# A change to a kernel

A Trainium2 kernel in raw Bass. Each change is traced through the code before it is run; then its result is given, and at the end why.

## The inputs

From the reference program:

~~~python
kernel_name = 'mk_decoder_postln_d2_seqx_r4_80c7e3'
~~~

The reference program's inputs, by name, type and shape:

~~~text
x: float32 [8, 256, 256]
ctx_1024: float32 [8, 120, 256]
L0_attn_kernel: float32 [3, 16, 256, 64]
L0_attn_WO: float32 [1, 1024, 256]
L0_xattn_Wq: float32 [256, 256]
L0_xattn_bq: float32 [256]
L0_xattn_Wk: float32 [256, 256]
L0_xattn_bk: float32 [256]
L0_xattn_Wv: float32 [256, 256]
L0_xattn_bv: float32 [256]
L0_xattn_Wo: float32 [256, 256]
L0_xattn_bo: float32 [256]
L0_ffn_w_gate: float32 [1024, 256]
L0_ffn_w_up: float32 [1024, 256]
L0_ffn_w_down: float32 [256, 1024]
L1_attn_ln1_g: float32 [256]
L1_attn_ln1_b: float32 [256]
L1_attn_ln2_g: float32 [256]
L1_attn_ln2_b: float32 [256]
L1_attn_Wq: float32 [256, 256]
L1_attn_bq: float32 [256]
L1_attn_Wk: float32 [256, 256]
L1_attn_bk: float32 [256]
L1_attn_Wv: float32 [256, 256]
L1_attn_bv: float32 [256]
L1_attn_Wi: float32 [256, 1]
L1_attn_bi: float32 [1]
L1_attn_Wf: float32 [256, 1]
L1_attn_bf: float32 [1]
L1_attn_Wo: float32 [256, 256]
L1_attn_bo: float32 [256]
L1_attn_W1: float32 [256, 768]
L1_attn_b1: float32 [768]
L1_attn_W2: float32 [768, 256]
L1_attn_b2: float32 [256]
L1_xattn_Wq: float32 [256, 256]
L1_xattn_bq: float32 [256]
L1_xattn_Wk1: float32 [256, 256]
L1_xattn_bk1: float32 [256]
L1_xattn_Wk2: float32 [256, 256]
L1_xattn_bk2: float32 [256]
L1_xattn_Wv1: float32 [256, 256]
L1_xattn_bv1: float32 [256]
L1_xattn_Wv2: float32 [256, 256]
L1_xattn_bv2: float32 [256]
L1_xattn_Wo: float32 [256, 256]
L1_xattn_bo: float32 [256]
L1_xattn_g0: float32 [256]
L1_xattn_beta0: float32 [256]
L1_xattn_g1: float32 [256]
L1_xattn_beta1: float32 [256]
L1_ffn_cn_w1: float32 [256, 256]
L1_ffn_cn_b1: float32 [256]
L1_ffn_cn_w2: float32 [256, 128]
L1_ffn_cn_b2: float32 [128]
L1_ffn_cn_w3: float32 [128, 64]
L1_ffn_cn_b3: float32 [64]
L1_ffn_cn_w4: float32 [64, 1]
L1_ffn_cn_b4: float32 [1]
L1_ffn_gc_w1: float32 [256, 128]
L1_ffn_gc_b1: float32 [128]
L1_ffn_gc_w2: float32 [128, 64]
L1_ffn_gc_b2: float32 [64]
L1_ffn_gc_w3: float32 [64, 1]
L1_ffn_gc_b3: float32 [1]
L1_ffn_adaptive_range: float32 [1]
~~~

## The kernel

This version passes the check below. Parts that the changes do not touch are left out, as marked.

~~~python
from contextlib import ExitStack
import concourse.bass as bass
from concourse import mybir
ALU = mybir.AluOpType
ACT = mybir.ActivationFunctionType
AX = mybir.AxisListType
F32 = mybir.dt.float32
BF16 = mybir.dt.bfloat16
P = 128
EPS = 1e-5
MAGIC = 12582912.0
COL_NAMES = ["L0_xattn_bq", "L0_xattn_bk", "L1_attn_ln1_g", "L1_attn_ln1_b", "L1_attn_ln2_g",
# ... lines 13 to 19 left out
    def __init__(self, sem, per, before=0, stride=1):
        self.sem, self.per, self.before, self.stride = sem, per, before, stride
    def rises(self, k):
        return self.before + self.stride * (k - 1) + 1
def first_pass(it):
    return isinstance(it, int) and it == 0
def wait(engine, signal, it, k):
    if signal.rises(k) > 0:
        engine.wait_ge(signal.sem, it * signal.per + signal.rises(k))
# ... lines 29 to 31 left out
def decoder(nc, I, out):
    x, ctx_in = I["x"], I["ctx_1024"]
    B, S, D = x.shape
# ... lines 35 to 37 left out
    KD = D // P
    NB = 2
    NI = B // NB
    T = NB * S // P
    TS = S // P
    N = NB * S
    J = H * DH0 // P
# ... lines 45 to 49 left out
    G3 = I["L1_ffn_cn_w3"].shape[1]
    CYCLES = 3
    NC = NB * M
    W0 = 1.0 / (DH0 * DH0 * H)
    with ExitStack() as es:
        def sb(name, shape, dt=F32):
            return es.enter_context(nc.sbuf_tensor(name, shape, dt))
        def signal(name, per=1):
            return Signal(es.enter_context(nc.semaphore(name)), per)
# ... lines 59 to 65 left out
        def bank(n):
            return PS[:, n, :]
# ... lines 68 to 79 left out
        def view(room, first, parts, shape, dt=F32):
            n = 1
            for d in shape:
                n *= d
            words = n if dt == F32 else n // 2
            flat = room[0:parts, first:first + words]
            flat = flat if dt == F32 else flat.bitcast(dt)
            names = ["abcde"[i] for i in range(len(shape))]
            return flat.rearrange("p (%s) -> p %s" % (" ".join(names), " ".join(names)),
                                  **dict(zip(names[1:], shape[1:])))
        wq0 = sb("wq0", [P, KD, H * DH0])
        wk0 = sb("wk0", [P, KD, H * DH0])
        wv0 = sb("wv0", [P, KD, H * DH0])
        wo0 = sb("wo0", [P, J, D])
# ... lines 94 to 103 left out
        n_w1 = view(late, 7168, P, [KD, D])
        n_w2 = view(late, 7680, P, [KD, G2])
        g_w1 = view(late, 7936, P, [KD, G2])
# ... lines 107 to 112 left out
        col, first = {}, 0
# ... lines 114 to 130 left out
        w_sum = sb("w_sum", [P, 3])
# ... lines 132 to 144 stand in the diff
        k0 = sb("k0", [P, 2, NB, 2, S])
# ... lines 146 to 150 left out
        o0t = view(work, 8192, P, [J, N])
# ... lines 152 to 210 left out
        e1 = view(work, 0, M, [2, HP, 2, S])
# ... lines 212 to 219 stand in the diff
        cpl = sb("cpl", [P, T])
        ncpl = sb("ncpl", [P, T])
# ... lines 222 to 233 stand in the diff
                                               "cols", "rows")}
# ... lines 235 to 238 left out
        small_ready = signal("small_ready")
# ... lines 240 to 245 left out
        w_rounded = signal("w_rounded")
# ... lines 247 to 254 stand in the diff
        rstd_ready, shift_ready = signals("rstd_ready", NORMS, NB), signals("shift_ready", NORMS, NB)
# ... lines 256 to 259 left out
        q0_done, k0_done = signal("q0_done", J), signal("k0_done", J)
        q0_kept, k0_kept = signal("q0_kept", J), signal("k0_kept", J)
        U0 = J * NB
# ... lines 263 to 266 left out
        av0_done, o0_kept = signal("av0_done", U0), signal("o0_kept", J)
        y0_done = signal("y0_done", TS)
# ... lines 269 to 303 left out
        GX = NB * KD
        q1_done, q1_kept = signal("q1_done", NB), signal("q1_kept", NB)
        s1_done, m1_done, p1_done = (signal(n, GX * HC) for n in ("s1_done", "m1_done", "p1_done"))
        i1_done, v1p_done, av1_done = (signal(n, 2 * GX) for n in ("i1_done", "v1p_done", "av1_done"))
# ... lines 308 to 311 left out
        x4b_done, z1g_done = signal("x4b_done"), signal("z1g_done", TS)
# ... lines 313 to 348 left out
                sp.dma_start(wo0[e * DH0:(e + 1) * DH0, :, :], wo[e]).then_inc(got["o0"].sem, 16)
# ... lines 350 to 378 left out
        def _(pe):
# ... lines 380 to 399 left out
            def project_rows(it, lhs, weight, kc, width, t, n):
                for k in range(kc):
                    mm = pe.matmul(bank(n)[:, (t % 2) * width:(t % 2 + 1) * width], lhs[:, k, t * P:(t + 1) * P],
                                   weight[:, k, :], start=(k == 0), stop=(k == kc - 1))
                return mm
# ... lines 405 to 434 left out
            def values0(it):
                if first_pass(it):
                    pe.wait_ge(got["v0"].sem, 16 * KD)
                for n in range(2 * T):
                    t, h = n // 2, n % 2
                    if n % (2 * TS) == 0:
                        wait(pe, kept["xa"], it, t // TS + 1)
# ... lines 442 to 459 stand in the diff
                wait(pe, k0_kept, it, j + 1)
# ... lines 461 to 476 left out
            def weigh0(it, u):
# ... lines 478 to 480 left out
                if b == 0:
                    wait(pe, o0_kept, it, j)
                for tt in range(TS):
                    for hh in range(2):
                        mm = pe.matmul(bank(6)[hh * DH0:(hh + 1) * DH0, b * S:(b + 1) * S],
# ... lines 486 to 499 stand in the diff
                    pe.wait_ge(prep_kept.sem, 4)
# ... lines 501 to 505 left out
            def context_feature_major(n, weight, src, done):
# ... lines 507 to 510 left out
                mm.then_inc(done.sem, 1)
            def context_token_major(n, weight, src, done):
# ... lines 513 to 516 left out
                mm.then_inc(done.sem, 1)
# ... lines 518 to 586 left out
            def down(it, t):
# ... lines 588 to 628 left out
            def mlp1(it, u):
                b, c0 = u // (C1 // 2), 2 * (u % (C1 // 2))
# ... lines 631 to 657 left out
            def weigh_1(it, m):
# ... lines 659 to 666 left out
                mm.then_inc(av1_done.sem, 1)
# ... lines 668 to 674 left out
            def out_1(it, b):
# ... lines 676 to 682 stand in the diff
                    else:
                        wait(pe, st_done, it, NB * (r - 1) + b + 1)
                    turn(it, "c%d" % r, xs["5"] if r == 0 else state[:, (r - 1) % 2], b)
                for b in range(NB):
                    wait(pe, kept["c%d" % r], it, b + 1)
# ... lines 688 to 693 stand in the diff
                        mm = pe.matmul(bank(4 + b)[:, 0:S], n_w2[:, k, :], h1[:, k, b * S:(b + 1) * S],
                                       start=(k == 0), stop=(k == KD - 1))
                    mm.then_inc(hh2_done.sem, 1)
                if r == 0:
                    global_net_2(it)
                for b in range(NB):
                    wait(pe, hh2_kept, it, NB * r + b + 1)
                    pe.matmul(bank(4 + b)[0:G3, S:2 * S], n_w3[:, :], h2[:, b * S:(b + 1) * S], start=True, stop=True
                              ).then_inc(hh3_done.sem, 1)
                if r == 0:
                    global_net_3(it)
                for b in range(NB):
                    wait(pe, hh3_kept, it, NB * r + b + 1)
                    for ts in range(TS):
                        t = TS * b + ts
                        mm = pe.matmul(bank(4 + b)[:, ts:ts + 1], h3[:, t * P:(t + 1) * P], n_w4[:, :], start=True, stop=True)
                    mm.then_inc(tf_done.sem, 1)
# ... lines 711 to 715 left out
            def global_net_2(it):
                wait(pe, gg1_kept, it, 1)
                pe.matmul(bank(6)[0:G3, NB:2 * NB], g_w2[:, :], gh1[:, :], start=True, stop=True).then_inc(gg2_done.sem, 1)
# ... lines 719 to 723 left out
            def start0(it):
                wait(pe, x_in, it, 16)
                for b in range(NB):
# ... lines 727 to 740 stand in the diff
                        if first_pass(it):
# ... lines 742 to 749 left out
                    if u == 8:
# ... lines 751 to 757 stand in the diff
                for n in range(UX + 1):
# ... lines 759 to 779 left out
            def layer1(it):
# ... lines 781 to 801 left out
                wait(pe, o1_kept, it, GX - 1)
                turn_normed(it, "z0", xs["z0"], 0)
                weigh_1(it, 2 * GX - 1)
                out_1(it, 0)
# ... lines 806 to 813 stand in the diff
                queries_1(it, b)
            def context_rest(it):
                for kv in range(2):
                    context1(it, kv)
                for kv in range(2):
                    context1_values(it, kv)
# ... lines 820 to 825 stand in the diff
            pe.wait_ge(got["x1"].sem, 16 * 2)
            pe.wait_ge(got["ffn1"].sem, 16 * 7)
            pe.wait_ge(small_ready.sem, N_SMALL)
            with pe.Fori(1, NI) as it:
# ... lines 830 to 844 stand in the diff
                                            scale=scale[:, c:c + 1], bias=bias[:, c:c + 1])
                op.then_inc(kept[name].sem, 1)
            def keep_queries(it, b, n, dst, bias, done, signal_kept):
                wait(act, done, it, b + 1)
# ... lines 849 to 852 left out
            def apply_norm(it, name, src, dst, b):
                wait(act, shift_ready[name], it, b + 1)
                for t in range(TS * b, TS * b + TS):
                    op = act.activation(dst[:, t, :], src(t), ACT.Identity, scale=rstd[:, t:t + 1], bias=nshift[:, t:t + 1])
                op.then_inc(normed[name].sem, 1)
            def of_res(t):
                return res[:, t, :]
            def keep_cross_weights():
                for i, n in enumerate(xw_names):
                    act.wait_ge(prep_turned.sem, i + 1)
                    act.copy(x0w[n][:, :, :].rearrange("p k d -> p (k d)"), bank(7)).then_inc(prep_kept.sem, 1)
            def keep_ffn_weights():
                for i, (n, w) in enumerate((("gate", wg16), ("up", wu16), ("down", wd16))):
                    for g in range(2):
                        u = 2 * i + g
                        act.wait_ge(prep16_turned.sem, u + 1)
                        dst = w[:, g, :] if n != "down" else w[:, 4 * g:4 * g + 4, :].rearrange("p k d -> p (k d)")
                        act.copy(dst, bank16(7)).then_inc(prep16_kept.sem, 1)
            def keep_q0(it, j):
                wait(act, q0_done, it, j + 1)
                act.mul(q0[:, j % 2, :], bank(0), W0).then_inc(q0_kept.sem, 1)
# ... lines 874 to 881 left out
            def keep_e0t(it, u):
                wait(act, t0_done, it, 2 * u + 2)
                act.copy(e0t[:, u % 2, 1, :, :].rearrange("p a b -> p (a b)"), bank(5)).then_inc(t0_kept_a.sem, 1)
            def keep_o0(it, j):
                wait(act, av0_done, it, NB * (j + 1))
                act.copy(o0t[:, j, :], bank(6)).then_inc(o0_kept.sem, 1)
# ... lines 888 to 902 stand in the diff
                    if u >= 2 and u % 2 == 1:
                        keep_o0(it, (u - 2) // 2)
                    if u % 2 == 0 and u // 2 + 1 < J:
# ... lines 906 to 911 stand in the diff
                        wait(act, ctx_turned, it, 1)
                        act.copy(ctxt[:, :, :].rearrange("p k n -> p (k n)"), bank(7)[:, 0:KD * NC]).then_inc(ctx_kept.sem, 1)
                    if u == 14 and first_pass(it):
# ... lines 915 to 922 stand in the diff
                        m = (n - 1) // 2
# ... lines 924 to 936 left out
                def keep_hidden(t):
                    wait(act, hq_turned, it, t + 1)
                    act.copy(hqt[:, t % 2, :, :].rearrange("p c s -> p (c s)"), bank16(4 + t % 2)).then_inc(hq_kept.sem, 1)
                keep_quantized(0)
                for t in range(T):
# ... lines 942 to 951 left out
                    wait(act, hq_turned, it, t - 1)
# ... lines 953 to 958 stand in the diff
            def context_rest(it):
                for kv in range(2):
                    wait(act, k1_done, it, kv + 1)
                    for c in range(KD):
                        op = act.activation(k1[:, kv, c, :], bank(kv)[:, c * NC:(c + 1) * NC], ACT.Identity,
                                            bias=col["L1_xattn_bk%d" % (kv + 1)][:, c:c + 1])
                    op.then_inc(k1_kept.sem, 1)
            def layer1(it):
# ... lines 967 to 976 left out
                for b in range(NB):
# ... lines 978 to 981 left out
                                            bias=bias_t[:, TS * b + tt:TS * b + tt + 1])
# ... lines 983 to 995 stand in the diff
                        wait(act, lm_done, it, u - 1)
# ... lines 997 to 1002 left out
# ... lines 1003 to 1012 stand in the diff
                    if r == 0:
                        wait(act, av1_done, it, m - 1)
# ... lines 1015 to 1019 left out
                    if n == GX // 2 * HC + 9:
                        apply_norm(it, "z0", lambda t: bank(2 + t // 2)[:, (t % 2) * D:(t % 2 + 1) * D], xs["z0"], 0)
# ... lines 1022 to 1030 stand in the diff
                    for b in range(NB):
                        wait(act, hh1_done, it, NB * r + b + 1)
                        for c in range(KD):
                            op = act.activation(h1[:, c, b * S:(b + 1) * S], bank(2 + b)[:, c * S:(c + 1) * S], ACT.Gelu,
                                                bias=col["L1_ffn_cn_b1"][:, c:c + 1])
                        op.then_inc(hh1_kept.sem, 1)
                    if r == 0:
# ... lines 1038 to 1043 stand in the diff
                                       bias=col["L1_ffn_cn_b2"][:, 0:1]).then_inc(hh2_kept.sem, 1)
                    if r == 0:
                        wait(act, gg2_done, it, 1)
                        act.activation(gh2[:, :], bank(6)[0:G3, NB:2 * NB], ACT.Gelu, bias=g_b2[:, 0:1]).then_inc(gg2_kept.sem, 1)
# ... lines 1048 to 1059 left out
            act.dma_start(cols[:, :], I["cols"]).then_inc(got["cols"].sem, 16)
            act.dma_start(n_b3[:, :], I["L1_ffn_cn_b3"].rearrange("(p c) -> p c", c=1)).then_inc(got["cols"].sem, 16)
            act.dma_start(g_b2[:, :], I["L1_ffn_gc_b2"].rearrange("(p c) -> p c", c=1)).then_inc(got["cols"].sem, 16)
            act.dma_start(rows[:, :, :], I["rows"].partition_broadcast(P)).then_inc(got["rows"].sem, 16)
# ... lines 1064 to 1078 stand in the diff
        def _(dve):
            def norm_stats(it, name, src, b):
# ... lines 1081 to 1091 left out
                dve.tensor_scalar(nmean[:, h], mv[:, h, 0], -1.0, None, ALU.mult).then_inc(var_ready[name].sem, 1)
            def norm_summed(it, name, b):
                wait(dve, summed[name], it, b + 1)
                norm_stats(it, name, of(res), b)
            def of(tile):
                return lambda t: tile[:, t, :]
            def halfbank(first, hf):
                return bank(first + hf).rearrange("p (t d) -> p t d", t=2)
            def pair(tile, hf):
                return tile[:, 2 * hf:2 * hf + 2, :]
# ... lines 1102 to 1113 left out
            def round_weight(i, n, step):
                flat = wn[n][:, :, :].rearrange("p a b -> p (a b)")
                if step == 0:
                    dve.wait_ge(w_scaled.sem, 2)
                    dve.tensor_scalar(flat, flat, w_scale[:, i:i + 1], MAGIC, ALU.mult, ALU.add).then_inc(w_rounding.sem, 1)
# ... lines 1119 to 1121 left out
                else:
                    dve.wait_ge(w_rounding.sem, 2 * i + 2)
                    dve.tensor_scalar(wn16[n][:, :], flat, -1.0, None, ALU.max).then_inc(w_rounded.sem, 1)
            def keep_k0(it, j):
                wait(dve, k0_done, it, j + 1)
                for hh in range(2):
                    rows = slice(hh * DH0, (hh + 1) * DH0)
                    op = dve.tensor_copy(k0[rows, j % 2, :, hh, :], bank(1)[rows, :].rearrange("p (b s) -> p b s", b=NB))
                op.then_inc(k0_kept.sem, 1)
# ... lines 1131 to 1139 left out
            def keep_e0t(it, u):
# ... lines 1141 to 1161 stand in the diff
                    if first_pass(it):
                        if 2 <= u < 5:
                            sum_weight(u - 2, ("gate", "up", "down")[u - 2])
# ... lines 1165 to 1180 left out
                    if u == 8:
                        wait(dve, vx_done, it, 1)
                        for b in range(NB):
                            op = dve.tensor_tensor(vxp[:, b, :, ::2, :],
                                                   bank(7)[0:M, b * D:(b + 1) * D].rearrange("p (a e d) -> p a e d", e=2, d=DH),
                                                   row["L0_xattn_bv"][0:M, :].rearrange("p (a e d) -> p a e d", e=2, d=DH), ALU.add)
# ... lines 1187 to 1193 stand in the diff
                    wait(dve, xb_done, it, 1)
                    dve.tensor_tensor(pair(res, b), halfbank(4, b), pair(xb, b), ALU.add).then_inc(summed["2"].sem, 1)
                    norm_summed(it, "2", b)
# ... lines 1197 to 1238 left out
                for t in range(T):
# ... lines 1240 to 1256 left out
                    dve.tensor_scalar(hscale[:, one], hinv[:, one], 127.0, None, ALU.mult).then_inc(h_scale.sem, 1)
# ... lines 1258 to 1263 stand in the diff
                    for t in range(TS * b, TS * b + TS):
                        op = dve.scalar_tensor_tensor(out=res[:, t, :], in0=bank(6 + b)[:, (t % 2) * D:(t % 2 + 1) * D],
                                                      scalar=down_scale[:, t:t + 1], in1=xs["2"][:, t, :],
                                                      op0=ALU.mult, op1=ALU.add)
                    op.then_inc(summed["3"].sem, 1)
# ... lines 1269 to 1273 left out
            def context_rest(it):
                for kv in range(2):
                    wait(dve, v1_done, it, kv + 1)
                    for b in range(NB):
                        op = dve.tensor_tensor(v1[:, kv, b, :], bank(2 + kv)[0:M, b * D:(b + 1) * D],
                                               row["L1_xattn_bv%d" % (kv + 1)][0:M, :], ALU.add)
                    op.then_inc(v1_kept.sem, 1)
            def layer1(it):
                wait(dve, fi_done, it, NB)
                dve.tensor_tensor(z_fi[:, :, :], bank(6)[:, 0:2 * T].rearrange("p (t e) -> p t e", e=2),
                                  bfi[:, :].unsqueeze(1).to_broadcast([P, T, 2]), ALU.add).then_inc(fi_z.sem, 1)
                wait(dve, fi_z, it, 1)
                dve.scalar_tensor_tensor(out=za_fi[:, :, :], in0=z_fi[:, :, :], scalar=-1.0, in1=z_fi[:, :, :],
                                         op0=ALU.mult, op1=ALU.max).then_inc(fi_abs.sem, 1)
# ... lines 1288 to 1340 left out
                def scale_values(m):
# ... lines 1342 to 1346 left out
                    wait(dve, av1_done, it, m - 1)
# ... lines 1348 to 1352 left out
                def keep_o1(g):
                    b, c = g // KD, g % KD
                    wait(dve, av1_done, it, 2 * g + 2)
# ... lines 1356 to 1360 left out
                for n in range(GX * HC):
                    m, par, r = n // HP, n // HP % 2, n % HP
                    wait(dve, s1_done, it, n + 1)
                    if r == 0:
# ... lines 1365 to 1371 stand in the diff
                    if n == GX // 2 * HC + 7:
                        stats_z0(0)
# ... lines 1374 to 1380 stand in the diff
                    wait(dve, out0_done, it, b + 1)
# ... lines 1382 to 1394 stand in the diff
                                      ).then_inc(x5_signed.sem, 1)
                for r in range(CYCLES):
                    if r == 0:
                        wait(dve, kept["c0"], it, NB)
# ... lines 1399 to 1405 left out
                        dve.tensor_scalar(base[:, :], gth[:, :], reach7[:, 0:1], 0.1, ALU.mult, ALU.add)
# ... lines 1407 to 1412 stand in the diff
                        h = slice(TS * b, TS * b + TS)
                        wait(dve, tf_tanh, it, NB * r + b + 1)
                        dve.tensor_scalar(cpl[:, h], tf[:, h], reach3[:, 0:1], base[:, b:b + 1], ALU.mult, ALU.add)
# ... lines 1416 to 1424 left out
                for b in range(NB):
# ... lines 1426 to 1429 left out
                    dve.scalar_tensor_tensor(out=pair(res, b)[:, :, 64:128], in0=start[:, :, 64:128], scalar=-1.0,
                                             in1=final[:, :, 64:128], op0=ALU.mult, op1=ALU.subtract
                                             ).then_inc(summed["out"].sem, 1)
# ... lines 1433 to 1437 left out
            dve.wait_ge(got["cols"].sem, 16 * N_COLS)
            dve.wait_ge(got["rows"].sem, 16 * N_ROWS)
            for dst, src, f in ((half_b4, b4, 0.5), (half_gb3, gb3, 0.5), (reach3, reach, 0.3), (reach7, reach, 0.7),
# ... lines 1441 to 1457 stand in the diff
        def _(pool):
            def pause(k):
                pool.tensor_tensor(pool_pause[:, k % 2:k % 2 + 1], minus_half[:, 0:1], minus_half[:, 0:1], ALU.add)
            def rstd_of(it, name, b):
                h = slice(TS * b, TS * b + TS)
                wait(pool, var_ready[name], it, b + 1)
                pool.tensor_tensor(rstd[:, h], var[:, h], minus_half[:, h], ALU.pow).then_inc(rstd_ready[name].sem, 1)
                wait(pool, rstd_ready[name], it, b + 1)
                pool.tensor_tensor(nshift[:, h], nmean[:, h], rstd[:, h], ALU.mult).then_inc(shift_ready[name].sem, 1)
# ... lines 1467 to 1473 stand in the diff
                    for st in range(TS):
                        for hh in range(2):
# ... lines 1476 to 1481 stand in the diff
                    pause(m)
                    for h in range(HC):
                        op = pool.tensor_scalar(kxm[:, m % 2, h, :], kx[:, c, b * M:(b + 1) * M],
                                                head_mask[:, h:h + 1], 1.0, ALU.mult, ALU.mult)
                    op.then_inc(kxm_done.sem, 1)
                wait(pool, av0_done, it, U0)
                wait(pool, kx_kept, it, 1)
                mask_x(0)
                mask_x(1)
                rstds_of(it, "1")
                wait(pool, normed["1"], it, NB)
                wait(pool, y0_done, it, TS)
                pool.tensor_tensor(xb[:, :, :], xs["1"][:, :, :], row["L0_xattn_bo"][:, :].unsqueeze(1).to_broadcast([P, T, D]),
                                   ALU.add).then_inc(xb_done.sem, 1)
                mask_x(2)
                mask_x(3)
                for n in ("2", "3", "h"):
                    rstds_of(it, n)
            def layer1(it):
# ... lines 1501 to 1516 left out
                pool.tensor_tensor(xb1[:, :, :], xs["4"][:, :, :], row["L1_xattn_beta1"][:, :].unsqueeze(1).to_broadcast([P, T, D]),
                                   ALU.add).then_inc(x4b_done.sem, 1)
                mask_1(2)
                mask_1(3)
                for b in range(NB):
                    rstd_of(it, "z0", b)
                    wait(pool, normed["z0"], it, b + 1)
                    h = slice(TS * b, TS * b + TS)
                    pool.tensor_tensor(aff[:, h, :], xs["z0"][:, h, :],
                                       row["L1_xattn_g0"][:, :].unsqueeze(1).to_broadcast([P, TS, D]), ALU.mult
                                       ).then_inc(z0g_done.sem, 1)
                    wait(pool, z0g_done, it, b + 1)
# ... lines 1529 to 1535 stand in the diff
            pool.memset(upto[:, :], 1.0).then_inc(filled.sem, 1)
# ... lines 1537 to 1560 left out
            pool.wait_ge(const_ready.sem, N_CONST)
# ... lines 1562 to 1569 stand in the diff
        "L1_attn_ln1_g", "L1_attn_ln1_b", "L1_attn_ln2_g", "L1_attn_ln2_b", "L1_attn_Wv", "L1_attn_bv",
# ... lines 1571 to 1598 left out
~~~

## The check

Each version is built for the chip and then run in the instruction-level simulator with its race detector on. The run must end, and the outputs must be finite and agree with the reference within bounds. A version can fail by a data race, a semaphore race, a deadlock, NaN or inf, wrong values, a read of memory that it has not written, or a refusal by the build. The simulator fills memory that was never written with NaN and refuses most reads of bytes that still belong to an earlier tile.

## Change 1, to the kernel above

~~~diff
--- before.py
+++ after.py
@@ -132,13 +132,15 @@
         xa = sb("xa", [P, T, D])
         ctx = sb("ctx", [M, NB, D])
         x3_room, xh_room, x5_room = sb("x3_room", [P, T * D]), sb("xh_room", [P, T * D]), sb("x5_room", [P, T * D])
-        xs = {n: sb("x_" + n, [P, T, D]) for n in ("1", "2")}
+        x1_room = sb("x1_room", [P, T * D])
+        xs = {"1": view(x1_room, 0, P, [T, D]), "2": sb("x_2", [P, T, D])}
         xs["m"] = xs["z0"] = xs["z1"] = xs["1"]
         xs["4"] = xs["2"]
         xs["3"], xs["h"], xs["5"] = (view(r, 0, P, [T, D]) for r in (x3_room, xh_room, x5_room))
         y = xs["5"]
         res = sb("res", [P, T, D])
         turned_a = sb("turned_a", [P, KD, N])
+        turned_x = view(x3_room, 0, P, [KD, N])
         work = sb("work", [P, 14016])
         v0 = view(work, 0, P, [T, H * DH0])
         q0 = view(work, 12288, P, [2, N])
@@ -212,8 +214,8 @@
         v1p = sb("v1p", [M, 2, HP, 2, 2, DH])
         o1 = view(work, 9984, P, [KD, N])
         aff = gated
-        state = view(work, 0, P, [2, T, D])
-        h1 = view(work, 2048, P, [KD, N])
+        state = view(work, 4096, P, [2, T, D])
+        h1 = view(work, 6144, P, [KD, N])
         h2 = view(work, 9984, P, [N])
         h3 = view(work, 9984 + N, G3, [N])
         tf = sb("tf", [P, T])
@@ -222,12 +224,12 @@
         gsum = sb("gsum", [P, KD, NB])
         gh1 = sb("gh1", [P, NB])
         gh2 = sb("gh2", [G3, NB])
-        gh2w = view(work, 3072, G3, [NB, P])
+        gh2w = view(work, 7168, G3, [NB, P])
         gth = sb("gth", [P, NB])
         base, nbase = sb("base", [P, NB]), sb("nbase", [P, NB])
         x0n = {n: view(late, 6144 + 512 * i, P, [KD, D]) for i, n in enumerate(xw_names)}
         wn = {"gate": view(late, 0, P, [C0, D]), "up": view(late, 2048, P, [C0, D]), "down": view(late, 4096, P, [KD, F0])}
-        wn16 = {n: view(r, 0, P, [2048], BF16) for n, r in zip(("gate", "up", "down"), (x3_room, xh_room, x5_room))}
+        wn16 = {n: view(r, 0, P, [2048], BF16) for n, r in zip(("gate", "up", "down"), (x1_room, xh_room, x5_room))}
         x_in = signal("x_in", 16)
         ctx_in_s = signal("ctx_in", 16)
         got = {n: signal("got_" + n) for n in ("v0", "qk0", "o0", "x0", "ffn0", "ctx", "attn1", "x1", "ffn1",
@@ -247,8 +249,9 @@
         prep16_turned = signal("prep16_turned")
         prep16_kept = signal("prep16_kept")
         signs_done = signal("signs_done")
-        TURNS = ("xa", "x1", "h", "m", "x4", "z0", "c0", "c1", "c2")
+        TURNS = ("x1", "h", "m", "x4", "z0", "c0", "c1", "c2")
         turned, kept = signals("turned", TURNS, NB), signals("turn_kept", TURNS, NB)
+        turned["xa"], kept["xa"] = signal("xa_turned", NB), signal("xa_kept", NB)
         NORMS = ("1", "2", "3", "h", "m", "4", "z0", "z1", "5", "out")
         summed = signals("summed", [n for n in NORMS if n not in ("h", "m", "z0")], NB)
         stats, aggr, var_ready = (signals(n, NORMS, NB) for n in ("stats", "aggr", "var_ready"))
@@ -442,18 +445,18 @@
                     if n >= 2:
                         wait(pe, (v0_kept_a, v0_kept_v)[n % 2], it, n // 2)
                     for k in range(KD):
-                        mm = pe.matmul(bank(2 + n % 2), turned_a[:, k, t * P:(t + 1) * P],
+                        mm = pe.matmul(bank(2 + n % 2), turned_x[:, k, t * P:(t + 1) * P],
                                        wv0[:, k, h * 512:(h + 1) * 512], start=(k == 0), stop=(k == KD - 1))
                     mm.then_inc(v0_done.sem, 1)
-            def project0(it, j):
+            def project0(it, j, kind):
                 if first_pass(it) and j == 0:
                     pe.wait_ge(got["qk0"].sem, 16 * 2 * KD)
-                for b, w, done, kept in ((0, wq0, q0_done, q0_kept), (1, wk0, k0_done, k0_kept)):
-                    wait(pe, kept, it, j)
-                    for k in range(KD):
-                        mm = pe.matmul(bank(b), w[:, k, j * P:(j + 1) * P], turned_a[:, k, :],
-                                       start=(k == 0), stop=(k == KD - 1))
-                    mm.then_inc(done.sem, 1)
+                w, done, read = ((wq0, q0_done, q0_kept), (wk0, k0_done, k0_kept))[kind]
+                wait(pe, read, it, j)
+                for k in range(KD):
+                    mm = pe.matmul(bank(kind), w[:, k, j * P:(j + 1) * P], turned_x[:, k, :],
+                                   start=(k == 0), stop=(k == KD - 1))
+                mm.then_inc(done.sem, 1)
             def scores0(it, u):
                 j, b = u // NB, u % NB
                 wait(pe, q0_kept, it, j + 1)
@@ -486,14 +489,19 @@
                                        v0[:, TS * b + tt, (2 * j + hh) * DH0:(2 * j + hh + 1) * DH0],
                                        e0t[:, u % 2, hh, tt, :], start=(tt == 0), stop=(tt == TS - 1))
                 mm.then_inc(av0_done.sem, 1)
-            def out0(it):
-                if first_pass(it):
-                    pe.wait_ge(got["o0"].sem, 16 * 2)
-                wait(pe, o0_kept, it, J)
-                for t in range(T):
-                    mm = project_rows(it, o0t, wo0, J, D, t, 2 + t // 2)
-                    if t % 2:
-                        mm.then_inc(y0_done.sem, 1)
+            def out0(it, t, lo, hi):
+                if t == 0 and lo == 0:
+                    if first_pass(it):
+                        pe.wait_ge(got["o0"].sem, 16 * 2)
+                    wait(pe, q0_kept, it, J)
+                    wait(pe, k0_kept, it, J)
+                if t == 0:
+                    wait(pe, o0_kept, it, hi)
+                for j in range(lo, hi):
+                    mm = pe.matmul(bank(t // 2)[:, (t % 2) * D:(t % 2 + 1) * D], o0t[:, j, t * P:(t + 1) * P], wo0[:, j, :],
+                                   start=(j == 0), stop=(j == J - 1))
+                if t % 2 and hi == J:
+                    mm.then_inc(y0_done.sem, 1)
             def turn_context(it):
                 wait(pe, ctx_in_s, it, 16)
                 if first_pass(it):
@@ -676,7 +684,7 @@
                 wait(pe, kept["z0"], it, b + 1)
                 wait(pe, p1_done, it, GX * HC - 3 + b)
                 project_batch(it, turned_a, c_w["Wo"], KD, b, 4 + b).then_inc(y5_done.sem, 1)
-            def coupling_net(it, r):
+            def coupling_net(it, r, then=None):
                 for b in range(NB):
                     if r == 0:
                         wait(pe, x5_signed, it, b + 1)
@@ -688,6 +696,9 @@
                     project_columns(n_w1, b, 2 + b, turned_a).then_inc(hh1_done.sem, 1)
                 if r == 0:
                     global_net_1(it)
+                if then is not None:
+                    for kind in range(2):
+                        project0(then, 0, kind)
                 for b in range(NB):
                     wait(pe, hh1_kept, it, NB * r + b + 1)
                     for k in range(KD):
@@ -727,14 +738,15 @@
                     turn(it, "xa", xa, b)
                 values0(it)
             def layer0(it):
-                project0(it, 0)
                 for u in range(U0 + 2):
                     if u < U0:
                         scores0(it, u)
+                    if u // 2 + 1 < J:
+                        project0(it, u // 2 + 1, u % 2)
                     if u >= 2:
                         weigh0(it, u - 2)
-                    if u % 2 == 0 and u // 2 + 1 < J:
-                        project0(it, u // 2 + 1)
+                    if u in (U0 - 1, U0 + 1):
+                        out0(it, u - (U0 - 1), 0, J - 2)
                     if 1 <= u <= U0:
                         turn0(it, u - 1)
                     if u == 2:
@@ -751,7 +763,8 @@
                         context0_values(it)
                     if u == 14 and first_pass(it):
                         turn_ffn_weights()
-                out0(it)
+                for t in range(T):
+                    out0(it, t, (J - 2, 0)[t % 2], J)
                 for b in range(NB):
                     turn_normed(it, "x1", xs["1"], b)
                     queries_x(it, b)
@@ -806,8 +819,9 @@
                 turn_back(it, 1)
                 turn_normed(it, "z0", xs["z0"], 1)
                 out_1(it, 1)
+            def layer1_ffn(it, then=None):
                 for r in range(CYCLES):
-                    coupling_net(it, r)
+                    coupling_net(it, r, then if r == CYCLES - 1 else None)
             def turn_x4(it, b):
                 wait(pe, normed["4"], it, b + 1)
                 turn(it, "x4", xs["4"], b)
@@ -820,6 +834,8 @@
             pe.wait_ge(const_ready.sem, N_CONST)
             pe.wait_ge(zeroed.sem, N_ZEROED)
             start0(0)
+            for kind in range(2):
+                project0(0, 0, kind)
             layer0(0)
             pe.wait_ge(got["ctx"].sem, 16 * 4)
             pe.wait_ge(got["attn1"].sem, 16 * (4 + 2 * KD))
@@ -830,15 +846,18 @@
                 context_rest(it - 1)
                 layer1(it - 1)
                 start0(it)
+                layer1_ffn(it - 1, then=it)
                 layer0(it)
             context_rest(NI - 1)
             layer1(NI - 1)
+            layer1_ffn(NI - 1)
         @blk.scalar
         def _(act):
             def keep(it, name, b, scale=None, bias=None):
                 wait(act, turned[name], it, b + 1)
                 if scale is None:
-                    op = act.copy(turned_a[:, :, b * S:(b + 1) * S], bank(b).rearrange("p (c s) -> p c s", c=KD))
+                    dst = turned_x if name == "xa" else turned_a
+                    op = act.copy(dst[:, :, b * S:(b + 1) * S], bank(b).rearrange("p (c s) -> p c s", c=KD))
                 else:
                     for c in range(KD):
                         op = act.activation(turned_a[:, c, b * S:(b + 1) * S], bank(b)[:, c * S:(c + 1) * S], ACT.Identity,
@@ -888,15 +907,17 @@
             def start0(it, last=None):
                 for b in range(NB):
                     keep(it, "xa", b)
-                if last is not None:
-                    wait(act, summed["out"], last, NB)
                 for t in range(T):
                     wait(act, v0_done, it, 2 * t + 1)
+                    if last is not None and t == 0:
+                        wait(act, av1_done, last, 2 * GX)
                     act.copy(v0[:, t, 0:512], bank(2)).then_inc(v0_kept_a.sem, 1)
-                    if last is not None and t in (1, 2):
-                        apply_norm(last, "out", of_res, y, t - 1)
-            def layer0(it):
-                keep_q0(it, 0)
+                    if last is not None:
+                        norm_before_ffn(last, t)
+            def norm_before_ffn(it, n):
+                name = ("z1", "5")[n // 2]
+                apply_norm(it, name, of_res, xs[name], n % 2)
+            def layer0(it, last=None):
                 for u in range(U0 + 2):
                     if u < U0:
                         exp0(it, u)
@@ -906,6 +927,8 @@
                         keep_q0(it, u // 2 + 1)
                     if 1 <= u <= U0:
                         keep_e0t(it, u - 1)
+                    if last is not None and u in (4, 5):
+                        apply_norm(last, "out", of_res, y, u - 4)
                     if u == 2 and first_pass(it):
                         keep_cross_weights()
                     if u == 4:
@@ -915,8 +938,8 @@
                         keep_ffn_weights()
                 for b in range(NB):
                     apply_norm(it, "1", of_res, xs["1"], b)
-                for b in range(NB):
                     keep(it, "x1", b)
+                for b in range(NB):
                     keep_queries(it, b, 6 + b, qx, col["L0_xattn_bq"], qx_done, qx_kept)
                 for n in range(UX + 1):
                     if n >= 1:
@@ -953,6 +976,7 @@
                     act.activation(hq[:, t % 2, :], hid[:, t % 2, :], ACT.Identity, bias=minus_magic[:, 0:1]
                                    ).then_inc(h_q.sem, 1)
                 keep_hidden(T - 1)
+                context_rest(it)
                 for n in ("3", "h"):
                     for b in range(NB):
                         apply_norm(it, n, of_res if n == "3" else (lambda t: xs["3"][:, t, :]), xs[n], b)
@@ -983,13 +1007,13 @@
                     op.then_inc(decay_done.sem, 1)
                 for b in range(NB):
                     apply_norm(it, "m", of_res, xs["m"], b)
+                    keep(it, "m", b, col["L1_attn_ln2_g"], col["L1_attn_ln2_b"])
                 def square(u):
                     b, c0 = u // (C1 // 2), 2 * (u % (C1 // 2))
                     wait(act, lm_done, it, u + 1)
                     act.activation(mt[:, c0:c0 + 2, b * S:(b + 1) * S], lm[:, u % 2, :].rearrange("p (c s) -> p c s", c=2),
                                    ACT.Square).then_inc(mt_done.sem, 1)
                 for b in range(NB):
-                    keep(it, "m", b, col["L1_attn_ln2_g"], col["L1_attn_ln2_b"])
                     for u in range(C1 // 2 * b, C1 // 2 * (b + 1)):
                         c0 = 2 * (u % (C1 // 2))
                         wait(act, z1_done, it, u + 1)
@@ -1003,10 +1027,13 @@
                 square(C1 - 1)
                 for b in range(NB):
                     apply_norm(it, "4", of_res, xs["4"], b)
+                    if b == 0:
+                        keep(it, "x4", 0)
                 for n in range(GX * HC):
                     if n in (0, 3):
                         b = n // 3
-                        keep(it, "x4", b)
+                        if b:
+                            keep(it, "x4", b)
                         keep_queries(it, b, 2 + b, q1, col["L1_xattn_bq"], q1_done, q1_kept)
                     m, par, r = n // HP, n // HP % 2, n % HP
                     wait(act, m1_done, it, n + 1)
@@ -1022,9 +1049,7 @@
                 keep(it, "z0", 0, col["L1_xattn_g0"], col["L1_xattn_beta0"])
                 apply_norm(it, "z0", lambda t: bank(2 + t // 2)[:, (t % 2) * D:(t % 2 + 1) * D], xs["z0"], 1)
                 keep(it, "z0", 1, col["L1_xattn_g0"], col["L1_xattn_beta0"])
-                for n in ("z1", "5"):
-                    for b in range(NB):
-                        apply_norm(it, n, of_res, xs[n], b)
+            def layer1_ffn(it, then=None):
                 for r in range(CYCLES):
                     for b in range(NB):
                         keep(it, "c%d" % r, b)
@@ -1038,6 +1063,8 @@
                         wait(act, gg1_done, it, 1)
                         act.activation(gh1[:, :], bank(6)[:, 0:NB], ACT.Gelu, scale=1.0 / S, bias=col["L1_ffn_gc_b1"][:, 0:1]
                                        ).then_inc(gg1_kept.sem, 1)
+                    if then is not None and r == CYCLES - 1:
+                        keep_q0(then, 0)
                     for b in range(NB):
                         wait(act, hh2_done, it, NB * r + b + 1)
                         act.activation(h2[:, b * S:(b + 1) * S], bank(4 + b)[:, 0:S], ACT.Gelu,
@@ -1064,15 +1091,18 @@
             act.dma_start(scalars[:, :], I["scalars"].partition_broadcast(P)).then_inc(got["rows"].sem, 16)
             act.wait_ge(got["cols"].sem, 16 * N_COLS)
             start0(0)
+            keep_q0(0, 0)
             layer0(0)
             act.wait_ge(small_ready.sem, N_SMALL)
             with act.Fori(1, NI) as it:
-                context_rest(it - 1)
                 layer1(it - 1)
                 start0(it, it - 1)
-                layer0(it)
-            context_rest(NI - 1)
+                layer1_ffn(it - 1, then=it)
+                layer0(it, last=it - 1)
             layer1(NI - 1)
+            for n in range(2 * NB):
+                norm_before_ffn(NI - 1, n)
+            layer1_ffn(NI - 1)
             for b in range(NB):
                 apply_norm(NI - 1, "out", of_res, y, b)
         @blk.vector
@@ -1141,21 +1171,22 @@
                 wait(dve, t0_done, it, 2 * u + 1)
                 dve.tensor_copy(e0t[:, u % 2, 0, :, :].rearrange("p a b -> p (a b)"), bank(4)).then_inc(t0_kept_v.sem, 1)
             def start0(it, last=None):
-                if last is not None:
-                    wait(dve, summed["out"], last, NB)
                 for t in range(T):
+                    if last is not None:
+                        sum_before_ffn(last, t)
                     wait(dve, v0_done, it, 2 * t + 2)
+                    if last is not None and t == 0:
+                        wait(dve, av1_done, last, 2 * GX)
                     dve.tensor_copy(v0[:, t, 512:1024], bank(3)).then_inc(v0_kept_v.sem, 1)
-                    if last is not None and t < NB:
-                        norm_summed(last, "out", t)
-            def layer0(it):
-                keep_k0(it, 0)
+            def layer0(it, last=None):
                 for u in range(U0 + 2):
                     if 1 <= u <= U0:
                         inverse0(it, u - 1)
                     if u < U0:
                         max0(it, u)
-                    if u % 2 == 0 and u // 2 + 1 < J:
+                    if last is not None and u in (3, 4):
+                        norm_summed(last, "out", u - 3)
+                    if u % 2 == 1 and u // 2 + 1 < J:
                         keep_k0(it, u // 2 + 1)
                     if 1 <= u <= U0:
                         keep_e0t(it, u - 1)
@@ -1187,7 +1218,7 @@
                         op.then_inc(vx_kept.sem, 1)
                 for b in range(NB):
                     wait(dve, y0_done, it, b + 1)
-                    dve.tensor_tensor(pair(res, b), halfbank(2, b), pair(xa, b), ALU.add).then_inc(summed["1"].sem, 1)
+                    dve.tensor_tensor(pair(res, b), halfbank(0, b), pair(xa, b), ALU.add).then_inc(summed["1"].sem, 1)
                     norm_summed(it, "1", b)
                 def sum_2(b):
                     wait(dve, yx_done, it, b + 1)
@@ -1258,6 +1289,10 @@
                     wait(dve, h_scale, it, t + 1)
                     dve.tensor_scalar(hid[:, t % 2, :], hid[:, t % 2, :], hscale[:, one], MAGIC, ALU.mult, ALU.add
                                       ).then_inc(h_tmp.sem, 1)
+                if first_pass(it):
+                    dve.wait_ge(got["ffn1"].sem, 16 * 7)
+                    dve.tensor_scalar(n_w1[64:128, 0, :], n_w1[64:128, 0, :], -1.0, None, ALU.mult).then_inc(small_ready.sem, 1)
+                    dve.tensor_scalar(g_w1[64:128, 0, :], g_w1[64:128, 0, :], -1.0, None, ALU.mult).then_inc(small_ready.sem, 1)
                 wait(dve, h_down, it, T)
                 for b in range(NB):
                     wait(dve, y3_done, it, b + 1)
@@ -1365,7 +1400,7 @@
                         wait(dve, p1_done, it, HP * (m - 1))
                     dve.tensor_reduce(nmax1[:, par, r, :], bank(4 + n % 4)[0:M, :].rearrange("p (v s) -> p v s", v=2), AX.X,
                                       ALU.max, negate=True).then_inc(m1_done.sem, 1)
-                    if r == 2 and m:
+                    if r == 1 and m:
                         scale_values(m - 1)
                     if r == 0 and par == 1 and m > 1:
                         keep_o1(m // 2 - 1)
@@ -1374,7 +1409,9 @@
                 scale_values(2 * GX - 1)
                 keep_o1(GX - 1)
                 stats_z0(1)
-                for b in range(NB):
+            def sum_before_ffn(it, n):
+                b = n % NB
+                if n < NB:
                     wait(dve, y5_done, it, b + 1)
                     dve.tensor_tensor(pair(res, b), halfbank(4, b), broad(row["L1_xattn_bo"]), ALU.add).then_inc(y5_biased.sem, 1)
                     wait(dve, y5_biased, it, b + 1)
@@ -1382,13 +1419,14 @@
                     dve.scalar_tensor_tensor(out=pair(res, b), in0=pair(res, b), scalar=0.0, in1=pair(aff, b),
                                              op0=ALU.max, op1=ALU.add).then_inc(summed["z1"].sem, 1)
                     norm_summed(it, "z1", b)
-                wait(dve, x4b_done, it, 1)
-                for b in range(NB):
+                else:
+                    wait(dve, x4b_done, it, 1)
                     wait(dve, normed["z1"], it, b + 1)
                     dve.tensor_tensor(pair(aff, b), pair(xs["z1"], b), broad(row["L1_xattn_g1"]), ALU.mult).then_inc(z1g_done.sem, 1)
                     wait(dve, z1g_done, it, b + 1)
                     dve.tensor_tensor(pair(res, b), pair(aff, b), pair(xb1, b), ALU.add).then_inc(summed["5"].sem, 1)
                     norm_summed(it, "5", b)
+            def layer1_ffn(it, then=None):
                 for b in range(NB):
                     wait(dve, normed["5"], it, b + 1)
                     dve.tensor_scalar(pair(xs["5"], b)[:, :, 64:128], pair(xs["5"], b)[:, :, 64:128], -1.0, None, ALU.mult
@@ -1407,6 +1445,8 @@
                         dve.tensor_scalar(nbase[:, :], gth[:, :], nreach7[:, 0:1], -0.1, ALU.mult, ALU.add
                                           ).then_inc(base_done.sem, 1)
                         wait(dve, base_done, it, 1)
+                    if then is not None and r == CYCLES - 1:
+                        keep_k0(then, 0)
                     old = xs["5"] if r == 0 else state[:, (r - 1) % 2]
                     new = state[:, r % 2]
                     for b in range(NB):
@@ -1441,17 +1481,19 @@
                                 (nreach3, reach, -0.3), (nreach7, reach, -0.7)):
                 dve.tensor_scalar(dst[:, :], src[:, :], f, None, ALU.mult).then_inc(small_ready.sem, 1)
             start0(0)
+            keep_k0(0, 0)
             layer0(0)
-            dve.wait_ge(got["ffn1"].sem, 16 * 7)
-            dve.tensor_scalar(n_w1[64:128, 0, :], n_w1[64:128, 0, :], -1.0, None, ALU.mult).then_inc(small_ready.sem, 1)
-            dve.tensor_scalar(g_w1[64:128, 0, :], g_w1[64:128, 0, :], -1.0, None, ALU.mult).then_inc(small_ready.sem, 1)
             with dve.Fori(1, NI) as it:
                 context_rest(it - 1)
                 layer1(it - 1)
                 start0(it, it - 1)
-                layer0(it)
+                layer1_ffn(it - 1, then=it)
+                layer0(it, last=it - 1)
             context_rest(NI - 1)
             layer1(NI - 1)
+            for n in range(2 * NB):
+                sum_before_ffn(NI - 1, n)
+            layer1_ffn(NI - 1)
             for b in range(NB):
                 norm_summed(NI - 1, "out", b)
         @blk.gpsimd
@@ -1467,7 +1509,7 @@
             def rstds_of(it, name):
                 for b in range(NB):
                     rstd_of(it, name, b)
-            def layer0(it):
+            def layer0(it, last=None):
                 for u in range(U0):
                     wait(pool, i0_done, it, u + 1)
                     pause(u)
@@ -1476,6 +1518,8 @@
                             op = pool.tensor_scalar(e0[:, u % 2, st, hh, :], e0[:, u % 2, st, hh, :],
                                                     inv0[:, u % 2, st, hh:hh + 1], 1.0, ALU.mult, ALU.mult)
                     op.then_inc(n0_done.sem, 1)
+                    if last is not None and u in (3, 4):
+                        rstd_of(last, "out", u - 3)
                 def mask_x(m):
                     b, c = m // KD, m % KD
                     wait(pool, sx_done, it, TS * (m - 1))
@@ -1529,7 +1573,7 @@
                     pool.tensor_tensor(aff[:, h, :], aff[:, h, :],
                                        row["L1_xattn_beta0"][:, :].unsqueeze(1).to_broadcast([P, TS, D]), ALU.add
                                        ).then_inc(out0_done.sem, 1)
-                for n in ("z1", "5", "out"):
+                for n in ("z1", "5"):
                     rstds_of(it, n)
             pool.memset(ident[:, :], 0.0).then_inc(filled.sem, 1)
             pool.memset(ident16[:, :], 0.0).then_inc(filled.sem, 1)
@@ -1562,8 +1606,9 @@
             layer0(0)
             with pool.Fori(1, NI) as it:
                 layer1(it - 1)
-                layer0(it)
+                layer0(it, last=it - 1)
             layer1(NI - 1)
+            rstds_of(NI - 1, "out")
 _INS = ["x", "ctx_1024", "L0_attn_kernel", "L0_attn_WO",
         "L0_xattn_Wq", "L0_xattn_bq", "L0_xattn_Wk", "L0_xattn_bk", "L0_xattn_Wv", "L0_xattn_bv", "L0_xattn_Wo", "L0_xattn_bo",
         "L0_ffn_w_gate", "L0_ffn_w_up", "L0_ffn_w_down",
~~~

### Trace

1. The hunks, in order.
- `xs["1"]` becomes a view of the new `x1_room`. `turned_x` is a view of `x3_room`.
- `state` moves to work 4096, `h1` to 6144, `gh2w` to 7168.
- The gate copy in `wn16` moves to `x1_room`.
- `xa` leaves `TURNS` and gets its own two semaphores.
- PE: `project0` is split by `kind`; `out0` is split by `t, lo, hi` and moves to banks 0 and 1; `coupling_net` takes `then`; `layer1_ffn` runs after the next `start0`.
- Act: `keep` picks `turned_x` for `xa`; z1/5 norms go into `start0`; the out norm goes to u = 4, 5; `context_rest` goes inside `layer0`; the x1, m and x4 keeps come earlier; `keep_q0(then, 0)` is in the last cycle.
- - DVE: `sum_before_ffn`; out stats at u = 3, 4; `keep_k0` at odd u; the `n_w1`/`g_w1` negations come earlier; `scale_values` goes at r == 1.
- Pool: out rstd after u = 3, 4.

2. Space and sizes. `x1_room` replaces a tensor of the same size, and the other changes are views, so SBUF does not grow. D = 256 and P = 128 give KD = 2; the widths 512 and 1024 in `v0` and the room sizes give N = 512, T = 4, TS = 2, J = 8, U0 = 16. `v0` fills 0..4096, `state` 4096..6144, `h1` 6144..7168, `gh2w` 7168..7424; `o0t` is 8192..12288, `q0` 12288..13312. `h2`/`h3` at 9984..11008 lie inside `o0t`.

3. Does the early `v0(it)` write hit live layer-1 data? `e1` starts at 0. With HP = 4 it is 2*4*2*256 = 4096 words, exactly the `v0` range. Its last readers are the PE weighings; Act and DVE both have `wait(act/dve, av1_done, last, 2 * GX)` before their first `v0` copy. `aff` and `xb1` live beside `e1` before the cross attention ends, so they cannot share its words. Closed.

4. Does `v0` then survive `layer1_ffn(it-1)`? `state`, `h1`, `gh2w`, `h2`, `h3` all start at 4096 or above. That is why they moved.

5. What of layer-0 tiles above 4096 (the `e0` and `e0t` offsets are left out)? Act's `exp0(it,0)` follows DVE's `max0`, which is queued after the final `state` read on the strict-FIFO DVE. `e0t` writes follow `t0_done`, queued on PE after every `h1`/`gh2w` read; the Trainium skill on TensorE states that matmuls complete in program order. `keep_o0` follows `av0_done`, likewise after the `h2`/`h3` reads. Closed for either offset.

6. `turned_x` shares `x3_room` with `xs["3"]`. Its write, `keep(it,"xa",b)`, is queued on Act behind `layer1(it-1)`, past the norm "4". Its last read is `project0(it,7,1)` at u = 13. `xs["3"]` is rewritten after the FFN sum. In pass 0 the gate copy would have collided, but it is now in `x1_room`; `xs["1"]` is written only after Act's u = 14 `keep_ffn_weights`, which waits `prep16_turned`. Closed.

7. Semaphore order. `signals(...)` gives offsets inside a shared count, so event order must match the name order. Now xa(it) precedes c0..c2(it-1), hence its own semaphores. For NORMS, out(it-1) at u = 3..5 still precedes "1"(it), and z1, 5, out stay in order. `small_ready` receives the same number of increments.

8. `start0(it)` by hand. DVE t=0: `y5_done` 1, sum z1/0, then `v0_done` 2, copy. Act t=0: `v0_done` 1, copy, normalise z1/0. t=1: z1/1. DVE t=2 waits `normed["z1"]` 1, given by Act at t=0; t=3 waits 2, given at t=1. PE n = 2 and 3 need only the t = 0 copies. Pool is in `rstds_of` z1, 5. No cycle. Banks: values use 2/3, y5 is read in 4/5, xa in 0/1; z0 readers of 2/3 were waited for through the normalised z0.

9. The banks after that: hh1 writes 2/3. Bank 2's last copy precedes Act's `keep c0`; bank 3's last DVE copy precedes `x5_signed`, which PE waits on. hh2 in 4/5 follows the y5 reads by the same chain. Closed.

10. `project0(then,0,kind)` writes banks 0/1 at r = 2. `wait(pe, read, it, 0)` is no wait, since `rises(0)` is 0. Is the bank free? PE has already waited `kept["c2"]` for both b. Act runs `keep_q0(then,0)` before hh2 and DVE `keep_k0(then,0)` before tf; both matmuls are issued before hh2. No cycle.

11. The u loop. u=0: q for j=1; u=1: k for j=1; u=12: q for 7; u=13: k for 7. Act keeps q at even u, DVE k at odd u. Scores of j=7 start at u=14. `q0[j%2]` was last read by j-2 before the new projection was issued. Closed.

12. `out0` at u=15: t=0, j 0..5, waits `q0_kept` 8, `k0_kept` 8 and `o0_kept` 6. Act supplies keep_o0(5) at u=13 after `av0_done` 12, issued at PE's u=13. At u=17: t=2, j 0..5 in bank 1. After the loop: t=0 with 6..7 after `o0_kept` 8, then t=1 with 0..7, t=2 with 6..7, t=3. Does a start flag clear an open group? By the Trainium skill on PSUM, a first matmul clears its whole bank's bits on the quadrants it writes, here all four. t=1 starts only after t=0 ended, and t=3 after t=2. Bank 1 holds nothing else between. `y0_done` rises twice, at t = 1 and 3, and DVE reads `halfbank(0,b)`. Closed.

13. Out norm. DVE u=3 stats out/0; pool after `i0_done` 4 (DVE u=4) gives the shift; Act u=4 applies. Of Act, DVE's u=4 `inverse0(3)` needs only the exp at u=3. Out/1 repeats one step later. `res` is rewritten after `y0_done`, which needs `o0_kept` 8, behind Act's u=5. Closed.

14. `context_rest` inside Act's `layer0` waits `k1_done`, which PE makes after `layer0(it)`. In pass 0 PE first needs `small_ready` N_SMALL; DVE now gives the last two before `h_down`, ahead of any norm that Act withholds. Otherwise this would be a cycle; it closes. `n_w1` and `g_w1` are read after `got["ffn1"]`.

15. Earlier keeps. x1, m and x4 half 0 are taken before the norm of half 1; PE's turn of half 0 needs only the norm of half 0. Writes to `turned_a` follow a PE turn queued after the old reads. `scale_values(m-1)` at r=1 needs group m-1 exponentials, whose maxima are already issued.

16. The sync queue's loop is left out. It must load context for `it` without first waiting for out(it-1), since PE's context turn at u=4 now precedes Act's u=5. The wait that guards `y` against its store is also unseen. Neither shows a fault.

17. Weighing: no fault on the printed lines. The riskiest new access is the early `v0` write over `e1`, closed by `wait(act, av1_done, last, 2 * GX)` and its DVE twin. The remaining doubt is the unseen sync queue, which would show as a deadlock. The forecast is a pass.

Verdict before the run: it passes the check (chance of passing: 77 in 100).

### Result

The version passed the check.

## Why change 1 passed

A near version deadlocked:

~~~text
DeadlockException: Deadlock detected!
simulate(): machine quiescent with 24 timeline(s) still parked — deadlock:
  Core 0: ACT waits for PE, PE waits for ACT.
  The program has branches, so an instruction said to be still to come may never run.
  Core 0: ACT is stuck at I-3979 (TensorCopy, kernel.py:859): turned (Sem128) is 14 and must be >= 19. PE I-1107 (Matmult, kernel.py:386) adds 1 on each pass of its loop, and PE is stuck in that loop at I-1649; 31 more instructions would add to it.
  Core 0: PE is stuck at I-1649 (Matmult, kernel.py:447): turn_kept (Sem129) is 12 and must be >= 19. ACT I-3644 (Activation, kernel.py:862) adds 1 on each pass of its loop, an
~~~

From that version to this one:

~~~diff
--- before.py
+++ after.py
@@ -250,6 +250,7 @@
         prep16_kept = signal("prep16_kept")
         signs_done = signal("signs_done")
-        TURNS = ("xa", "x1", "h", "m", "x4", "z0", "c0", "c1", "c2")
+        TURNS = ("x1", "h", "m", "x4", "z0", "c0", "c1", "c2")
         turned, kept = signals("turned", TURNS, NB), signals("turn_kept", TURNS, NB)
+        turned["xa"], kept["xa"] = signal("xa_turned", NB), signal("xa_kept", NB)
         NORMS = ("1", "2", "3", "h", "m", "4", "z0", "z1", "5", "out")
         summed = signals("summed", [n for n in NORMS if n not in ("h", "m", "z0")], NB)
~~~

It holds because turns of `xa` are counted apart from the others: `turned["xa"], kept["xa"] = signal("xa_turned", NB), signal("xa_kept", NB)`. `wait` asks for `it * signal.per + signal.rises(k)`, so a shared count works only if its names rise in list order on every trip. That rule comes from the code.

The change moves `start0(it)` ahead of `layer1_ffn(it-1)`, so `xa` of trip 1 is turned before `c0`, `c1`, `c2` of trip 0. In the near version `xa` stood first in nine `TURNS` with NB = 2, so per is 18 and its first wait on trip 1 is 18 + 1 = 19. Before that only six names have risen, 12; the two `xa` turns bring `turned` to 14. The message shows exactly this: `turned` is 14 and must be >= 19 on ACT, and `turn_kept` is 12 and must be >= 19 on PE. The missing increments are those of the c turns, queued behind both waits.

With its own count, `xa` waits for 2 + 1 = 3 on trip 1. The remaining eight names have per 16: `c0` of trip 0 waits for 11, and `x1` of trip 1 for 17, after all of `c2`. `NORMS` needs no split, since "out" of one trip still precedes "1" of the next.

On a chip. No chip run of this version is shown, and a pass in the simulator leaves that open.

The trace in hindsight. The forecast was right. Step 7 decided it: it says that `xa` now precedes the c turns of the trip before, "hence its own semaphores", though without the counts 19, 14 and 12. The recounts hold: 4096 words for `v0`, `keep_o0(5)` at u = 13 after `av0_done` 12, and k for j = 7 at u = 13.

Step 3 rested on a guess, "With HP = 4", and on unprinted offsets of `aff` and `xb1`. Step 6 relied on left-out readers of `xs["3"]`, and step 16 on the left-out sync queue. The pass settles step 16's deadlock doubt and these overlaps for the simulator only.

To carry over. When a change lets work of the next trip overtake work of this one, recompute the wait values of every semaphore whose count several names share: a name that now rises out of list order needs its own count, or wait values that follow the new order.
